# A change to a kernel

A Trainium2 kernel in raw Bass. Each change is traced through the code before it is run; then its result is given, and at the end why.

## The kernel

This version passes the check below. Parts that the changes do not touch are left out, as marked.

~~~python
from contextlib import ExitStack
import concourse.bass as bass
from concourse import mybir
ALU = mybir.AluOpType
ACT = mybir.ActivationFunctionType
AX = mybir.AxisListType
F32 = mybir.dt.float32
F16 = mybir.dt.float16
P = 128
C = 384
CB = C // P
H = W = 192
GROUPS = 32
GC = C // GROUPS
ROWS = 8
STEPS = H // ROWS
CHUNK = ROWS * W
# ... lines 18 to 24 left out
PAIR = 2 * HC
# ... lines 26 to 30 left out
KL = 13
PAD = KL // 2
KS = 3
TH, TW = 8, 16
TI = H // TH + 1
TJ = W // TW + 1
OI, OJ = H // TH, W // TW
NS, NU = 2, 2
HALF_ROWS = TH // 2
HP = P // 2
XW = TJ * TW
GRP = 16
NG = C // GRP
JX = NU * TW + TW - 1
TCH = TI * GRP * TJ
TIP = 26
BAND = P // GRP
NBAND = OI // BAND
RUN = TW * NU * 2
KRUN = NS * TH * RUN
TOP = (TH - 1, HALF_ROWS - 1)
JR = TOP[0] + KL
ETAPS = KL - (TH + 1)
# ... lines 54 to 57 left out
def at(step, n):
    return isinstance(step, int) and step == n
def address(eng, elements, size=4):
    if not isinstance(elements, int):
        eng.compute_val(elements * size)
    return elements
def group_affine(nc, tag, stats, member, mean, rstd):
    with ExitStack() as ctx:
        def sb(name, shape):
            return ctx.enter_context(nc.sbuf_tensor(f"{tag}_{name}", shape, F32))
        def sem(name):
            return ctx.enter_context(nc.semaphore(f"{tag}_{name}"))
# ... lines 70 to 98 left out
        def _(dve):
# ... lines 100 to 106 left out
            for b in range(CB):
                V.bn_aggr(chan[:, b, :], stats[:, b, :, :].rearrange("p n s -> p (n s)")).then_inc(chan_ready, 1)
# ... lines 109 to 116 left out
def stage_statistics(nc, x3, stats, wT, whi, wlo, w_large, w_small, norms, kern, scale, shift, ident, place, member, ahead):
    XBUFS = 4
    REC = CHUNK // 512
    with ExitStack() as ctx:
        xs = ctx.enter_context(nc.sbuf_tensor("st_x", [P, XBUFS, CB, CHUNK], F32))
        x_in = [ctx.enter_context(nc.semaphore(f"st_x_in{i}")) for i in range(XBUFS)]
        x_used = ctx.enter_context(nc.semaphore("st_x_used"))
        def sb(name, shape):
            return ctx.enter_context(nc.sbuf_tensor(f"st_{name}", shape, F32))
        def sem(name):
            return ctx.enter_context(nc.semaphore(f"st_{name}"))
# ... lines 128 to 133 left out
        made, placed = sem("made"), sem("placed")
# ... lines 135 to 139 left out
        def _(sp):
# ... lines 141 to 148 left out
            with sp.Fori(1, STEPS // XBUFS) as r:
                for i in range(XBUFS):
                    address(sp, (r * XBUFS + i) * CHUNK)
                    sp.wait_ge(x_used, r * XBUFS + i - XBUFS + 1)
                    sp.dma_start(xs[:, i], src[:, :, bass.ds((r * XBUFS + i) * CHUNK, CHUNK)]).then_inc(x_in[i], 16)
            ahead.first_load(sp)
        @block.gpsimd
        def _(gp):
            nc.gpsimd.memset(ident[:, :], 0.0).then_inc(made, 1)
            gp.wait_ge(made, 1)
            nc.gpsimd.affine_select(ident[:, :], ident[:, :], [[-1, P]], ALU.not_equal, 1.0,
                                    base=0, channel_multiplier=1).then_inc(made, 1)
            nc.gpsimd.memset(member[:, :, :], 1.0 / GC).then_inc(made, 1)
            nc.gpsimd.memset(place[:, :], 0.0).then_inc(placed, 1)
            gp.wait_ge(placed, 1)
            nc.gpsimd.affine_select(place[:, :], place[:, :], [[-1, 2 * P]], ALU.not_equal, 1.0,
                                    base=P // 2, channel_multiplier=1).then_inc(placed, 1)
            gp.wait_ge(made, 3)
            for b in range(CB):
                view = member[:, b, :].rearrange("p (g k) -> p g k", k=GC)
                nc.gpsimd.affine_select(view, view, [[-GC, GROUPS], [0, GC]], ALU.is_ge, 0.0,
                                        base=b * P, channel_multiplier=1).then_inc(made, 1)
            gp.wait_ge(made, 3 + CB)
            for b in range(CB):
                view = member[:, b, :].rearrange("p (g k) -> p g k", k=GC)
                nc.gpsimd.affine_select(view, view, [[GC, GROUPS], [0, GC]], ALU.is_ge, 0.0,
                                        base=GC - 1 - b * P, channel_multiplier=-1).then_inc(made, 1)
            gp.wait_ge(made, 3 + 2 * CB)
# ... lines 177 to 185 left out
        def _(dve):
# ... lines 187 to 214 left out
            mid = KL // 2
# ... lines 216 to 222 left out
def qkv_start(nc, ctx, x3, b_qkv, w_dw, b_dw, temp, scales, tq, av):
    def sb(name, shape):
        return ctx.enter_context(nc.sbuf_tensor(f"qk_{name}", shape, F32))
# ... lines 226 to 229 left out
    c_in = ctx.enter_context(nc.semaphore("qk_c_in"))
    x_in = [ctx.enter_context(nc.semaphore(f"qk_x_in{b}")) for b in range(CB)]
# ... lines 232 to 243 left out
    def load(sp, t, b):
        sp.dma_start(xf[:, b], src[:, b, bass.ds(t * CHUNK, CHUNK)]).then_inc(x_in[b], 16)
# ... lines 246 to 252 left out
def stage_qkv(nc, start, whi, wlo, mean, rstd, ident, kern, inv_norm, v_dram, toep_dram, edge_dram, gram):
# ... lines 254 to 272 left out
    with ExitStack() as ctx:
        def sb(name, shape, dt=F32):
            return ctx.enter_context(nc.sbuf_tensor(f"qk_{name}", shape, dt))
        def ps(name, shape):
            return ctx.enter_context(nc.psum_tensor(f"qk_{name}", shape, F32))
        def sem(name):
            return ctx.enter_context(nc.semaphore(f"qk_{name}"))
# ... lines 280 to 323 left out
        def wait_taps(eng, u, o, k=ROUND):
            eng.wait_ge(taps_done, tap_index(u, o, k) + 1)
        def run(eng, step):
            for t in range(2):
                step(t, t % 2)
            with eng.Fori(1, UNITS // 2 - 1) as i:
                step(i * 2, 0, True)
                step(i * 2 + 1, 1, True)
            for t in range(UNITS - 2, UNITS + 1):
                step(t, t % 2)
        @block.sync
        def _(sp):
# ... lines 336 to 345 left out
            for b in range(CB):
                for h, lo, n in ((0, 0, TOP[0]), (1, 0, TOP[1]), (1, TOP[1] + KL, JR - TOP[1] - KL)):
                    sp.dma_start(toep_dram[b * P:(b + 1) * P, h, :, lo * RUN:(lo + n) * RUN],
                                 blank[:, 0:n * RUN].unsqueeze(1).broadcast_to([P, TW, n * RUN])).then_inc(blank_out, 16)
            def step(t, par, inner=False):
                def store(i):
# ... lines 352 to 355 left out
                    sp.dma_start(vdst[:, i, bass.ds(u * UX, n)], dw[:, ring(up, QK + i), 0:n]).then_inc(v_out[i], 16)
# ... lines 357 to 384 left out
            for b in range(CB):
                sp.wait_ge(late_out[b], 16 * NU * TW)
# ... lines 387 to 390 left out
        def _(act):
# ... lines 392 to 398 left out
            def high(t, par, half, b):
                act.wait_ge(norm_ready, t * CB + b + 1)
                if not (isinstance(t, int) and t < 2 * HALF):
                    act.wait_ge(qkv_done, (t - half) // 2 * SLOTS - SLOTS if isinstance(t, int)
                                else (t - half) * (SLOTS // 2) - SLOTS)
                nc.scalar.activation(xhi[:, par, half, b], xf[:, b], ACT.Copy).then_inc(hi_ready, 1)
            def bands(ix, n):
                b, part = n // 2, n % 2
                if part == 0 and not at(ix, 0):
                    act.wait_ge(band_out[b], ix * 16)
                window = bass.AP(padw, (b * 2 + part) * KL * JX + ix,
# ... lines 410 to 412 left out
                if part == 1:
                    act.wait_ge(band_made, ix * (2 * CB) + n + 1)
                    v = toep_dram[b * P:(b + 1) * P, 0, bass.ds(ix, 1), TOP[0] * RUN:JR * RUN].rearrange("p a n -> p (a n)")
                    act.dma_start(bass.AP(v.tensor, v.offset, [[2 * TW * JR * RUN, P], [TW * JR * RUN - (TOP[0] - TOP[1]) * RUN, 2],
                                                               [1, KL * RUN]]),
                                  band[:, b].rearrange("p j x u a -> p (j x u a)").unsqueeze(1)
                                  .broadcast_to([P, 2, KL * RUN])).then_inc(band_out[b], 16)
# ... lines 420 to 441 left out
            def turned(u, par, o):
# ... lines 443 to 456 left out
                nc.scalar.activation(dw[:, ring(par, o), 0:n], dw[:, ring(par, o), 0:n], ACT.Square,
                                     accum_out=nrm[:, o, bass.ds(u, 1)]).then_inc(sq_done, 1)
# ... lines 459 to 500 left out
            for b in range(CB):
                act.wait_ge(band_out[b], 16 * TW)
# ... lines 503 to 505 left out
        def _(gp):
# ... lines 507 to 512 left out
            gp.wait_ge(pad_made, 1)
            for b in range(CB):
                inside = [padw[:, b, k, :, TW - 1:TW - 1 + KL] for k in range(2)]
                G.tensor_copy(inside[0], kern[:, b]).then_inc(pad_made, 1)
                gp.wait_ge(pad_made, 2 + 2 * b)
# ... lines 518 to 520 left out
            gp.wait_ge(pad_made, 1 + 2 * CB)
            def late_taps(ix):
                for b in range(CB):
                    if not at(ix, 0):
                        gp.wait_ge(late_out[b], ix * (16 * NU))
                    for part in range(2):
                        window = bass.AP(padw, (b * 2 + part) * KL * JX + (KL - ETAPS) * JX + ix,
                                         [[CB * 2 * KL * JX, P], [TW, NU], [JX, ETAPS], [1, TW]])
                        G.tensor_copy(late[:, b, :, 0:ETAPS, :, part], window).then_inc(late_made, 1)
# ... lines 530 to 533 left out
        def _(dve):
# ... lines 535 to 540 left out
            def low(t, par, half, b):
                dve.wait_ge(hi_ready, t * CB + b + 1)
                if not (isinstance(t, int) and t < 2 * HALF):
                    dve.wait_ge(qkv_done, (t - half) // 2 * SLOTS - SLOTS if isinstance(t, int)
# ... lines 545 to 622 left out
            def step(t, par, inner=False):
                live, prev = inner or t < UNITS, inner or t >= 1
                for s in range(SLOTS if live else SPILL):
                    if live:
                        if s < JPO and s % 2 == 0:
                            pe.wait_ge(lo_ready, (t * 2 + s // 2) * CB + CB)
                        if not at(t, 0) or s >= NQB:
                            pe.wait_ge(max_done, t * SLOTS + s - NQB + 1)
                        o, j = s // JPO, s % JPO
                        for h in range(2):
                            n = 0
                            for b in range(CB):
                                for w, x in ((whi, xhi), (whi, xlo), (wlo, xhi)):
                                    at_row = (j % 2 * 2 + h) * 2 * W
                                    ins = nc.tensor.matmul(qbank[s % NQB][:, h, 0:2 * W], w[:, b, o * P:(o + 1) * P],
                                                           x[:, par, j // 2, b, at_row:at_row + 2 * W],
                                                           start=n == 0, stop=n == CB * PASSES - 1)
                                    n += 1
                        ins.then_inc(qkv_done, 1)
                        if s % JPO == 3 and s >= 15:
                            transposes(t, par, (s - 15) // JPO)
                    if prev and s in GRAM_AT:
                        grams(t - 1, *GRAM_AT[s])
            run(pe, step)
def stage_attention(nc, gram, inv_norm, place, tq, av, ident, pt, project):
# ... lines 648 to 650 left out
    with ExitStack() as ctx:
        def sb(name, shape):
            return ctx.enter_context(nc.sbuf_tensor(f"at_{name}", shape, F32))
        def ps(name):
            return ctx.enter_context(nc.psum_tensor(f"at_{name}", [P, 512], F32))
        def sem(name):
            return ctx.enter_context(nc.semaphore(f"at_{name}"))
# ... lines 658 to 664 left out
        top = sb("top", [PAIR, NPAIR, TOPK[1] // 8 + 1, 8])
# ... lines 666 to 683 left out
        def _(gp):
            nc.gpsimd.memset(half[:, :], 1.0).then_inc(halves, 1)
            gp.wait_ge(halves, 1)
# ... lines 687 to 705 left out
        def _(dve):
# ... lines 707 to 782 left out
            for b, n in ((0, 1), (2, 3)):
                dve.wait_ge(placed, n)
                lo, hi = max(0, (b * P // PAIR) * PAIR), min(C, ((b * P + P - 1) // PAIR + 1) * PAIR)
                V.tensor_copy(pt[:, b, lo:hi], obank[b][:, lo:hi]).then_inc(moved, 1)
# ... lines 787 to 806 left out
def project_start(nc, ctx, x3, v_dram, wpT, b_proj, bp):
    def sb(name, shape, dt=F32):
        return ctx.enter_context(nc.sbuf_tensor(f"pr_{name}", shape, dt))
    def sem(name):
        return ctx.enter_context(nc.semaphore(f"pr_{name}"))
    vb = sb("vb", [P, 2, CB, PX])
    xb = sb("xb", [P, 2, CB, CHUNK])
    x1 = sb("x1", [P, 2, CB, TJ, TW, TH])
# ... lines 815 to 820 left out
    def load(sp, t, par):
        sp.dma_start(vb[:, par], vsrc[:, :, bass.ds(t * PX + PW, PX)]).then_inc(v_in[par], 16)
        sp.dma_start(xb[:, par], src[:, :, bass.ds(t * CHUNK, CHUNK)]).then_inc(x_in[par], 16)
# ... lines 824 to 828 left out
    def padding(gp):
        flat = x1[:, :, :, :, :, :].rearrange("p r b j x y -> p (r b) (j x y)")
        nc.gpsimd.memset(flat[:, :, 0:PAD * TH], 0.0).then_inc(zeroed, 1)
        nc.gpsimd.memset(flat[:, :, (PAD + W) * TH:XW * TH], 0.0).then_inc(zeroed, 1)
        nc.gpsimd.memset(flat[:, 0:CB, PAD * TH:(PAD + W) * TH].rearrange("p b (x y) -> p b x y", y=TH)[:, :, :, 0:PAD],
# ... lines 834 to 839 left out
def stage_project(nc, start, pt, ident, stats, patch_dram, toep_dram, member, kern, scale, shift, bp, conv):
    NTR = 4
    runs = [(b, j, min(NTR, TJ - j)) for b in range(CB) for j in range(0, TJ, NTR)]
    NRUN = len(runs)
    RPB = NRUN // CB
    FIRST_REC, REC = 1, 3
    need = [sorted({c // P for h in range(HEADS) if h * HC < (o + 1) * P and (h + 1) * HC > o * P
                    for c in (h * HC, (h + 1) * HC - 1)}) for o in range(CB)]
    with ExitStack() as ctx:
        def sb(name, shape, dt=F32):
            return ctx.enter_context(nc.sbuf_tensor(f"pr_{name}", shape, dt))
        def sem(name):
            return ctx.enter_context(nc.semaphore(f"pr_{name}"))
# ... lines 853 to 891 stand in the diff
            with eng.Fori(head // 2, tail // 2) as i:
                step(i * 2, 0, True)
                step(i * 2 + 1, 1, True)
            for t in range(tail, STEPS + 1):
                step(t, t % 2)
        @block.sync
        def _(sp):
# ... lines 899 to 909 stand in the diff
                    if inner:
                        sp.compute_val(t * CB + CB)
                    sp.wait_ge(att_done, t * CB + CB)
                    sp.wait_ge(x1_done, t * CB + CB)
                    start.load(sp, t + 2, par)
# ... lines 915 to 928 stand in the diff
            nc.gpsimd.memset(padr[:, :, :, :], 0.0).then_inc(pad_zero, 1)
            make(gp, "pool", nc.gpsimd.tensor_copy)
        AVG_AT, VAR_AT, ROOT_AT = 7, 10, 10
        ORDER = ("A0", "T0", "A1", "T1", "A2", "T2", "T3", "Y0", "T4", "Y1", "Y2", "T5", "Y3", "T6", "Y4", "T7",
# ... lines 933 to 969 stand in the diff
            def add(par, b, buf, y, row, n):
                out = x1[:, buf, b].rearrange("p j x y -> p (j x) y")[:, PAD:PAD + W, row:row + 2 * n - 1:2]
                x = xb[:, par, b, :].rearrange("p (y x c) -> p y x c", x=PW, c=2)[:, y:y + 2 * n - 1:2]
                low = ybank[b][:, y // 2 * PW:(y // 2 + n) * PW].rearrange("p (y x) -> p y x", y=n)
                return nc.vector.tensor_tensor(out.rearrange("p (x c) y -> p y x c", c=2), x,
                                               low.unsqueeze(3).broadcast_to([P, n, PW, 2]), ALU.add)
            def record(n, b, pixels):
                return nc.vector.bn_stats(stats[:, b, bass.ds(n, 1), :].rearrange("p a s -> p (a s)"), pixels)
            def step(t, par, inner=False):
                if inner or t < STEPS:
                    dve.wait_ge(x_in[par], (t // 2) * 16 + 16 if isinstance(t, int) else (t - par) * 8 + 16)
                    for b in range(CB):
                        if inner or t >= 1:
                            dve.wait_ge(tr_done, t * NRUN - NRUN + (b + 1) * RPB)
                            dve.wait_ge(st_done, t * CB - CB + b + 1)
                        dve.wait_ge(proj_done, t * CB + b + 1)
                        for r in range(2):
                            add(par, b, par, r, PAD + r, 1)
                            ins = add(par, b, 1 - par, 2 + r, r, PAD // 2)
                        ins.then_inc(x1_done, 1)
                        dve.wait_ge(x1_done, t * CB + b + 1)
                        flat = x1[:, par, b].rearrange("p j x y -> p (j x) y")[:, PAD:PAD + W, :]
                        if at(t, 0):
                            ins = record(0, b, flat[:, :, PAD:TH])
                        else:
                            for k in range(REC):
                                ins = record(t * REC - REC + FIRST_REC + k, b,
                                             flat[:, k * W // REC:(k + 1) * W // REC, :].rearrange("p x y -> p (x y)"))
                        ins.then_inc(st_done, 1)
            run(dve, step)
            for b in range(CB):
                flat = x1[:, STEPS % 2, b].rearrange("p j x y -> p (j x) y")[:, PAD:PAD + W, :]
                for k in range(REC):
                    ins = record(STEPS * REC - REC + FIRST_REC + k, b, flat[:, k * W // REC:(k + 1) * W // REC, 0:PAD])
            ins.then_inc(st_done, 1)
            dve.wait_ge(st_done, STEPS * CB + 1)
# ... lines 1006 to 1012 left out
            for b in range(CB):
                V.bn_aggr(chan[:, b, :], stats[:, b, :, :].rearrange("p n s -> p (n s)")).then_inc(chan_ready, 1)
# ... lines 1015 to 1017 left out
            dve.wait_ge(conv.masked, 6)
            side = conv.side
# ... lines 1020 to 1038 left out
            V.tensor_tensor(parts[1], kern[:, :, mid, :], parts[0], ALU.subtract).then_inc(pad_ready, 1)
# ... lines 1040 to 1042 left out
            for k in range(2):
                dve.wait_ge(spread, k + 1)
                V.tensor_copy(conv.cst[:, :, k], wide[k][:, 0:C]).then_inc(cst_ready, 1)
        @block.tensor
        def _(pe):
            pe.wait_ge(c_in, 32)
            def patches(t, par, n):
                b, j0, k = runs[n]
                if n % RPB == 0:
                    pe.wait_ge(x1_done, STEPS * CB if at(t, STEPS) else t * CB + b + 1)
                if not (at(t, 0) and n < 2):
# ... lines 1054 to 1058 left out
            def step(t, par, inner=False):
                for kind, n in ((w[0], int(w[1:])) for w in ORDER):
                    if kind == "T" and (inner or t >= 1):
                        patches(t - 1, 1 - par, n)
                    elif kind == "A" and (inner or t < STEPS):
                        if n == 0:
                            pe.wait_ge(v_in[par], (t // 2) * 16 + 16 if isinstance(t, int) else (t - par) * 8 + 16)
                        if inner or t >= 1:
                            pe.wait_ge(gelu_done, t * CB - CB + n + 1)
                        for k, b in enumerate(need[n]):
                            ins = nc.tensor.matmul(abank[n][:, 0:PX], pt[:, b, n * P:(n + 1) * P], vb[:, par, b, :],
                                                   start=k == 0, stop=k == len(need[n]) - 1)
                        ins.then_inc(att_done, 1)
                    elif kind == "Y" and (inner or t < STEPS):
                        o, b = n // CB, n % CB
                        if n == 0:
                            pe.wait_ge(gelu_done, t * CB + CB)
                        if b == 0 and (inner or t >= 1):
                            pe.wait_ge(x1_done, t * CB - CB + o + 1)
                        ins = nc.tensor.matmul(ybank[o][:, 0:PX], wp[:, b, o * P:(o + 1) * P], ge[:, b, :],
                                               start=b == 0, stop=b == CB - 1)
                        if b == CB - 1:
                            ins.then_inc(proj_done, 1)
            def averages(bank, values, done):
# ... lines 1083 to 1086 left out
                ins.then_inc(done, 1)
            run(pe, step)
            for n in range(NRUN):
# ... lines 1090 to 1093 left out
                    pe.wait_ge(dev_ready, 1)
                    averages(var, lambda b: dev[:, b:b + 1], var_done)
                patches(STEPS, STEPS % 2, n)
            pe.wait_ge(per_ready, 1)
            for k in range(3):
                for b in range(CB):
# ... lines 1100 to 1106 stand in the diff
    raw = sb("raw", [P, 2, TI, GRP, TJ])
    cst = sb("cst", [P, C, 3])
    side = sb("side", [P, 4])
    colsel = sb("colsel", [P, 2])
# ... lines 1111 to 1125 stand in the diff
    def masks(gp):
        G = nc.gpsimd
        G.memset(colsel[:, :], 1.0).then_inc(masked, 1)
        G.memset(rowsel[:, :], 1.0).then_inc(masked, 1)
        gp.wait_ge(masked, 2)
        G.affine_select(colsel[:, :], colsel[:, :], [[-HP, 2]], ALU.is_ge, 0.0,
                        base=-PAD * HALF_ROWS, channel_multiplier=1).then_inc(masked, 1)
        G.affine_select(rowsel[:, :], rowsel[:, :], [[-HALF_ROWS, TW]], ALU.is_ge, 0.0,
                        base=-HP - (PAD - HALF_ROWS), channel_multiplier=1).then_inc(masked, 1)
        gp.wait_ge(masked, 4)
        G.affine_select(colsel[:, :], colsel[:, :], [[HP, 2]], ALU.is_ge, 0.0,
                        base=HP - 1, channel_multiplier=-1).then_inc(masked, 1)
        G.affine_select(rowsel[:, :], rowsel[:, :], [[HALF_ROWS, TW]], ALU.is_ge, 0.0,
                        base=HP + HALF_ROWS - 1, channel_multiplier=-1).then_inc(masked, 1)
# ... lines 1140 to 1145 stand in the diff
    NTOEP = start.NTOEP
    NPC = 4
    CPP = GRP // NPC
    NCB = 4
    NBB = 3
    TPB = 4
    FILLS = NBAND * OJ // TPB
    NPIX = OI * OJ
    EI = TI - NS
    with ExitStack() as ctx:
        def sb(name, shape, dt=F32):
            return ctx.enter_context(nc.sbuf_tensor(f"cv_{name}", shape, dt))
        def sem(name):
            return ctx.enter_context(nc.semaphore(f"cv_{name}"))
        raw, cst, side, raw_in, sent = start.raw, start.cst, start.side, start.raw_in, start.sent
        toep = sb("toep", [P, NTOEP, KRUN], F16)
        norm = sb("norm", [P, 2, CPP, TJ, TI])
        hi = sb("hi", [P, GRP, TJ, TIP], F16)
        lo = sb("lo", [P, GRP, TJ, TIP], F16)
        hi_next = sb("hi_next", [P, GRP, TJ, OI], F16)
        lo_next = sb("lo_next", [P, GRP, TJ, OI], F16)
        hi_last = sb("hi_last", [P, GRP, OJ, OI], F16)
        lo_last = sb("lo_last", [P, GRP, OJ, OI], F16)
        late = sb("late", [P, GRP, 2, ERUN], F16)
        res = sb("res", [P, 2, NBAND, OJ, GRP, BAND])
        rows = sb("rows", [P, NBAND, TH, W])
# ... lines 1172 to 1174 left out
        toep_in = [sem(f"toep_in{i}") for i in range(NTOEP)]
# ... lines 1176 to 1180 left out
                                                     sem("rows_done"))
        out_done = [sem(f"out_done{i}") for i in range(NBAND)]
        block = ctx.enter_context(nc.Block())
        shift = [(s, u) for s in range(NS) for u in range(NU)]
        def part_of(q):
            return slice(q * CPP, (q + 1) * CPP)
# ... lines 1187 to 1203 stand in the diff
                address(sp, ch * (TW * JR * RUN), 2)
                if not isinstance(g, int) or ch >= NTOEP:
                    sp.wait_ge(conv_done, ch - NTOEP + 1)
                v = toep_dram[bass.ds(ch, 1)].rearrange("a h i n -> (a h i) n")
                sp.dma_start(toep[:, c % NTOEP, :],
                             bass.AP(v.tensor, v.offset, [[JR * RUN, 2 * TW], [RUN, HALF_ROWS], [1, KRUN]])).then_inc(
                                 toep_in[c % NTOEP], 16)
            def load_late(g, q):
                first = g * GRP + q * CPP
                address(sp, first * (P * ERUN), 2)
                sp.dma_start(late[:, part_of(q), 0, :],
# ... lines 1215 to 1233 stand in the diff
                        if at(g, 0) and c == 0:
                            sp.wait_ge(late_zero, 1)
                        if at(g, 0) and c < NPC:
                            load_late(0, c)
                        if c in LATE_AT:
# ... lines 1239 to 1248 stand in the diff
            SPLIT_AT = {3: 0, 7: 1, 11: 2}
            LAST_AT = {4: 0, 8: 1, 12: 2}
            def store(g, bd):
                act.wait_ge(rows_done, g * FILLS + (bd + 1) * (FILLS // NBAND))
                act.dma_start(out3[bass.ds(g * GRP, GRP), bd * BAND * TH * W:(bd + 1) * BAND * TH * W]
                              .rearrange("c (t n) -> c t n", t=BAND),
                              rows[:, bd].rearrange("p y x -> p (y x)")).then_inc(out_done[bd], 16)
            def split(g, q):
                act.wait_ge(edge_done, g * NPC + q + 1)
                free(act, g, q)
                nc.scalar.activation(hi[:, part_of(q), :, 0:TI].rearrange("p c j i -> p (c j) i"),
                                     norm[:, q % 2].rearrange("p c j i -> p (c j) i"), ACT.Copy).then_inc(hi_done, 1)
            def last_high(g, q):
                act.wait_ge(hi_done, g * NPC + q + 1)
                for u in range(NU):
                    ins = nc.scalar.activation(hi_last[u * HP:(u + 1) * HP, part_of(q), :, 0:EI],
                                               hi[0:HP, part_of(q), u:u + OJ, NS:TI], ACT.Copy)
# ... lines 1266 to 1269 left out
            def step(g, par, inner=False):
                if not inner and g >= NG:
                    for bd in range(NBAND):
                        store(g - 1, bd)
                    return
                split(g, NPC - 1)
                if inner or g >= 2:
                    act.wait_ge(back_done, g * FILLS - FILLS)
                for c in range(GRP):
                    if (inner or g >= 1) and c in STORE_AT:
                        store(g - 1, STORE_AT.index(c))
                    act.wait_ge(conv_done, g * GRP + c + 1)
                    nc.scalar.activation(res[:, par, :, :, c, :],
                                         cbank[c % NCB][:, 0:NPIX].rearrange("p (j b i) -> p b j i", b=NBAND, j=OJ),
                                         ACT.Identity, bias=cst[:, bass.ds(g * GRP + c, 1), 2], scale=UNSCALE).then_inc(res_done, 1)
                    if c == 0:
                        last_high(g, NPC - 1)
                    if c in SPLIT_AT and (inner or g + 1 < NG):
                        split(g + 1, SPLIT_AT[c])
                    if c in LAST_AT and (inner or g + 1 < NG):
                        last_high(g + 1, LAST_AT[c])
            run(act, step, tail=NG - 2)
            for bd in range(NBAND):
                act.wait_ge(out_done[bd], 16 * NG)
        @block.vector
        def _(dve):
            V = nc.vector
            PARTS = CPP + 1
            def normalise(g, par, q):
                if q == 0:
                    dve.wait_ge(raw_in[par], (g // 2 + 1) * (32 * start.NPART) if isinstance(g, int)
# ... lines 1301 to 1323 left out
            def next_rows(g, q):
                V.tensor_copy(hi_next[:, part_of(q)], hi[:, part_of(q), :, 1:1 + OI]).then_inc(hi_next_done, 1)
                dve.wait_ge(lo_done, g * NPC + q + 1)
                V.tensor_copy(lo_next[:, part_of(q)], lo[:, part_of(q), :, 1:1 + OI]).then_inc(lo_next_done, 1)
# ... lines 1328 to 1353 left out
            def step(g, par, inner=False):
                back = inner or g >= 1
                live = inner or g < NG
                more = inner or g + 1 < NG
                for kind, n in ((w[0], int(w[1:])) for w in (FIRST if at(g, 0) else ORDER)):
                    if kind == "B" and back:
                        bring(g - 1, n)
                    elif kind == "N" and more:
                        normalise(g + 1, 1 - par, n)
                    elif kind == "L" and n == NPC - 1 and live:
                        split(g, n)
                    elif kind == "L" and n < NPC - 1 and more:
                        split(g + 1, n)
            run(dve, step, tail=NG - 2)
        @block.tensor
        def _(pe):
            FIRST_BACK = 2
            def back(g, par, n):
                if not (at(g, 0) and n < NBB):
# ... lines 1373 to 1378 left out
            def channel(g, c):
                bank = cbank[c % NCB]
                taps = toep[:, c % NTOEP, :].rearrange("p (s m v) -> p s v m", s=NS, m=P)
                few = late[:, c].rearrange("p r (m v) -> p v (r m)", v=2)
                whole = bank[:, 0:NPIX].rearrange("p (j i) -> p j i", j=OJ)
                for u in range(NU):
                    for k, (part, x) in enumerate(((0, hi), (0, lo), (1, hi))):
                        nc.tensor.matmul(whole, taps[:, 0, u * 2 + part], x[:, c, u:u + OJ, 0:OI],
                                         start=u == 0 and k == 0, stop=False, skip_group_check=True)
                for part, x in ((0, hi_last), (0, lo_last), (1, hi_last)):
                    nc.tensor.matmul(whole[:, :, 0:EI], few[:, part], x[:, c, :, 0:EI], start=False, stop=False, skip_group_check=True)
                for u in range(NU):
                    for k, (part, x) in enumerate(((0, hi_next), (0, lo_next), (1, hi_next))):
                        ins = nc.tensor.matmul(whole, taps[:, 1, u * 2 + part], x[:, c, u:u + OJ, :],
                                               start=False, stop=u == NU - 1 and k == 2, skip_group_check=True)
                ins.then_inc(conv_done, 1)
            def step(g, par, inner=False):
                live = inner or g < NG
                for c in range(GRP):
                    if live:
                        q = c // CPP
                        if c % CPP == 0:
                            for ready in (hi_next_done, lo_next_done, hi_last_done, lo_last_done):
                                pe.wait_ge(ready, g * NPC + q + 1)
                            pe.wait_ge(late_in[q], g * 16 + 16)
                        pe.wait_ge(toep_in[c % NTOEP], g * (16 * GRP // NTOEP) + 16 * (c // NTOEP + 1))
                        if inner or g >= 1 or c >= NCB:
                            pe.wait_ge(res_done, g * GRP + c - NCB + 1)
                        channel(g, c)
                    f = c - FIRST_BACK
                    if (inner or g >= 1) and 0 <= f < FILLS:
                        if f == 0:
                            pe.wait_ge(res_done, g * GRP)
                        back(g - 1, 1 - par, f)
            run(pe, step)
def mk_conv_kernel(nc, a, out):
# ... lines 1415 to 1421 stand in the diff
        def sb(name, shape):
            return ctx.enter_context(nc.sbuf_tensor(name, shape, F32))
        ident = sb("ident", [P, P])
        place = sb("place", [P, 2 * P])
        inv_norm = sb("inv_norm", [P, 2 * CB])
# ... lines 1427 to 1430 left out
        kern = sb("kern", [P, CB, KL, KL])
        scale, shift = sb("scale", [P, 3, CB]), sb("shift", [P, 3, CB])
        REC0, REC1 = STEPS * (CHUNK // 512), STEPS * 3 + 1
        norms = [a[f"{n}_{k}"] for k in "lsi" for n in "gbmv"]
        with ExitStack() as gram_bank:
            gram = gram_bank.enter_context(nc.psum_tensor("gram", [P, 512], F32))
            with (nc.sbuf_tensor("whi", [P, CB, 3 * C], F16) as whi, nc.sbuf_tensor("wlo", [P, CB, 3 * C], F16) as wlo):
                with ExitStack() as first:
                    qkv = qkv_start(nc, first, x3, a["b_qkv"], a["w_dw"], a["b_dw"], a["temperature"],
                                    [a[f"a{n}"] for n in range(1, 5)], tq, av)
                    with nc.sbuf_tensor("stats0", [P, CB, REC0, 6], F32) as stats:
                        stage_statistics(nc, x3, stats, a["w_qkv_T"], whi, wlo, a["w_large"], a["w_small"], norms,
                                         kern, scale, shift, ident, place, member, qkv)
# ... lines 1444 to 1450 stand in the diff
                stage_attention(nc, gram, inv_norm, place, tq, av, ident, pt, project)
                gram_bank.close()
                stage_project(nc, project, pt, ident, stats, patch_dram, toep_dram, member, kern, scale, shift, bp, conv)
        stage_depthwise(nc, conv, toep_dram, edge_dram, ident, out3)
def kernel(**inputs):
    import numpy as np
    import concourse.bacc as bacc
    from concourse import mybir as mb
# ... lines 1459 to 1461 left out
    for name, value in inputs.items():
# ... lines 1463 to 1468 left out
        handles[short] = nc.dram_tensor(f"in_{short}", value.shape, mb.dt.from_np(value.dtype), kind="ExternalInput").ap()
    out = nc.dram_tensor("out_0", (1, C, H, W), F32, kind="ExternalOutput").ap()
# ... lines 1471 to 1473 left out
~~~

## The check

Each version is built for the chip and then run in the instruction-level simulator with its race detector on. The run must end, and the outputs must be finite and agree with the reference within bounds. A version can fail by a data race, a semaphore race, a deadlock, NaN or inf, wrong values, a read of memory that it has not written, or a refusal by the build. The simulator fills memory that was never written with NaN and refuses most reads of bytes that still belong to an earlier tile.

## Change 1, to the kernel above

~~~diff
--- before.py
+++ after.py
@@ -853,39 +853,32 @@
         vb, xb, x1, wp, c_in, zeroed = start.vb, start.xb, start.x1, start.wp, start.c_in, start.zeroed
         v_in, x_in = start.v_in, start.x_in
         ge = sb("ge", [P, CB, PX])
-        turned = sb("turned", [P, CB, P, TJ])
+        spare = conv.raw[:, 1].rearrange("p i c j -> p (i c j)")[:, 0:CB * P * TJ]
+        turned = [sb("turned", [P, CB, P, TJ]), spare.rearrange("p (b c j) -> p b c j", b=CB, c=P)]
         abank = [ctx.enter_context(nc.psum_tensor(f"pr_ab{i}", [P, 512], F32)) for i in range(CB)]
         ybank = [ctx.enter_context(nc.psum_tensor(f"pr_yb{i}", [P, 512], F32)) for i in range(CB)]
         tbank = [ctx.enter_context(nc.psum_tensor(f"pr_tb{i}", [P, 512], F32)) for i in range(2)]
         att_done, gelu_done, proj_done = sem("att_done"), sem("gelu_done"), sem("proj_done")
         x1_done, st_done = sem("x1_done"), sem("st_done")
         tr_done, tr_out = sem("tr_done"), sem("tr_out")
-        stored = [sem(f"stored{b}") for b in range(CB)]
+        stored = [[sem(f"stored{k}{b}") for b in range(CB)] for k in range(2)]
         chan = sb("chan", [P, CB, 2])
         mean, dev, std, rstd, eps, small = (sb("mean", [P, CB]), sb("dev", [P, CB]), sb("std", [P, CB]), sb("rstd", [P, CB]),
                                             sb("eps", [P, 1]), sb("small", [P, 1]))
         inv, moved, per = sb("inv", [P, CB]), sb("moved", [P, CB]), sb("per", [P, 3, CB])
-        padr = sb("padr", [P, CB, 2, JX], F16)
-        row = sb("row", [P, CB, TW, TW, NU, 2], F16)
+        padr = conv.padr
         avg, var, wide = abank[0], abank[1], ybank
         link, eps_ready, chan_ready, avg_done, dev_ready, var_done, std_ready = (
             sem("link"), sem("eps_ready"), sem("chan_ready"), sem("avg_done"), sem("dev_ready"), sem("var_done"), sem("std_ready"))
         pad_zero, pad_ready, per_ready, spread, cst_ready = (
             sem("pad_zero"), sem("pad_ready"), sem("per_ready"), sem("spread"), sem("cst_ready"))
-        made = [sem(f"made{b}") for b in range(CB)]
         mid = KL // 2
-        SHARE = {"dve": ((0, 0, 0), (0, 0, 1)), "act": ((0, 1, 0), (1, 0, 0), (1, 0, 1), (1, 1, 0), (2, 0, 0), (2, 0, 1)),
-                 "pool": ((0, 1, 1), (1, 1, 1), (2, 1, 0), (2, 1, 1))}
+        SHARE = {"dve": ((0, 0), (0, 1)), "act": ((1, 0),), "pool": ((1, 1),)}
         block = ctx.enter_context(nc.Block())
         def make(eng, who, copy):
             eng.wait_ge(pad_ready, 1)
-            for b, part, u in SHARE[who]:
-                window = bass.AP(padr, (b * 2 + part) * JX + u * TW, [[CB * 2 * JX, P], [1, TW], [1, TW]])
-                copy(row[:, b, :, :, u, part], window).then_inc(made[b], 1)
-        def send(eng, b, h):
-            eng.wait_ge(made[b], 2 * NU)
-            eng.dma_start(toep_dram[b * P:(b + 1) * P, h, :, (TOP[h] + mid) * RUN:(TOP[h] + mid + 1) * RUN],
-                          row[:, b].rearrange("p i x u a -> p i (x u a)")).then_inc(conv.sent[b], 16)
+            for part, u in SHARE[who]:
+                conv.middle(copy, 0, part, u)
         def run(eng, step, head=2, tail=STEPS):
             for t in range(head):
                 step(t, t % 2)
@@ -899,11 +892,11 @@
             def step(t, par, inner=False):
                 if inner or t >= 1:
                     for b in range(CB):
-                        address(sp, (t - 1) * (GRP * TJ) + b * (P // GRP) * TI * GRP * TJ)
+                        address(sp, (t - 1) * (NG * GRP * TJ) + b * (P // GRP) * GRP * TJ)
                         sp.wait_ge(tr_out, t * NRUN - NRUN + (b + 1) * RPB)
                         sp.dma_start(
-                            patch_dram[:, b * (P // GRP):(b + 1) * (P // GRP), bass.ds(t - 1, 1), :].rearrange("p g a n -> p g (a n)"),
-                            turned[:, b].rearrange("p (g c) j -> p g (c j)", c=GRP)).then_inc(stored[b], 16)
+                            patch_dram[:, bass.ds(t - 1, 1), b * (P // GRP):(b + 1) * (P // GRP), :].rearrange("p a g n -> p (a g n)"),
+                            turned[1 - par][:, b].rearrange("p c j -> p (c j)")).then_inc(stored[1 - par][b], 16)
                 if inner or t + 2 < STEPS:
                     address(sp, (t + 2) * PX + PW)
                     address(sp, (t + 2) * CHUNK)
@@ -915,14 +908,17 @@
             run(sp, step, tail=STEPS - 2)
             for b in range(CB):
                 sp.wait_ge(tr_out, STEPS * NRUN + (b + 1) * RPB)
-                sp.dma_start(patch_dram[:, b * (P // GRP):(b + 1) * (P // GRP), STEPS, :],
-                             turned[:, b].rearrange("p (g c) j -> p g (c j)", c=GRP)).then_inc(stored[b], 16)
-            sp.wait_ge(stored[0], 16 * (STEPS + 1))
+                sp.dma_start(patch_dram[:, STEPS, b * (P // GRP):(b + 1) * (P // GRP), :].rearrange("p g n -> p (g n)"),
+                             turned[STEPS % 2][:, b].rearrange("p c j -> p (c j)")).then_inc(stored[STEPS % 2][b], 16)
+            sp.wait_ge(stored[0][0], 16 * (STEPS // 2 + 1))
+            sp.wait_ge(stored[1][0], 16 * (STEPS // 2))
             conv.first_load(sp)
-            for b in range(CB):
-                send(sp, b, 0)
+            sp.wait_ge(conv.made[0], 2 * NU)
+            for h in range(2):
+                conv.send(sp, 0, h, 0, GRP, conv.sent_first)
             for b in range(1, CB):
-                sp.wait_ge(stored[b], 16 * (STEPS + 1))
+                sp.wait_ge(stored[0][b], 16 * (STEPS // 2 + 1))
+                sp.wait_ge(stored[1][b], 16 * (STEPS // 2))
         @block.gpsimd
         def _(gp):
             conv.masks(gp)
@@ -933,37 +929,35 @@
                  "Y5", "T8", "Y6", "T9", "Y7", "T10", "Y8", "T11")
         @block.scalar
         def _(act):
-            def evacuate(t, n):
+            def evacuate(t, par, n):
                 b, j, k = runs[n]
-                if n % RPB == 0 and not at(t, 0):
-                    act.wait_ge(stored[b], t * 16)
+                if n % RPB == 0 and not (isinstance(t, int) and t < 2):
+                    act.wait_ge(stored[par][b], t // 2 * 16 if isinstance(t, int) else (t - par) * 8)
                 act.wait_ge(tr_done, t * NRUN + n + 1)
-                nc.scalar.activation(turned[:, b, :, j:j + k].rearrange("p c j -> p j c"),
+                nc.scalar.activation(turned[par][:, b, :, j:j + k].rearrange("p c j -> p j c"),
                                      tbank[n % 2][:, 0:k * P].rearrange("p (j c) -> p j c", j=k),
                                      ACT.Copy).then_inc(tr_out, 1)
             def step(t, par, inner=False):
                 for kind, n in ((w[0], int(w[1:])) for w in ORDER):
                     if kind == "T" and (inner or t >= 1):
-                        evacuate(t - 1, n)
+                        evacuate(t - 1, 1 - par, n)
                     elif kind == "A" and (inner or t < STEPS):
                         if n == 0 and (inner or t >= 1):
                             act.wait_ge(proj_done, t * CB)
                         act.wait_ge(att_done, t * CB + n + 1)
                         nc.scalar.activation(ge[:, n, :], abank[n][:, 0:PX], ACT.Gelu).then_inc(gelu_done, 1)
-            run(act, step)
+            run(act, step, head=4)
             for n in range(ROOT_AT):
-                evacuate(STEPS, n)
+                evacuate(STEPS, STEPS % 2, n)
             act.wait_ge(eps_ready, 1)
             nc.scalar.activation(small[:, :], eps[:, :], ACT.Sqrt)
             act.wait_ge(var_done, 1)
             nc.scalar.activation(std[:, :], var[:, 0:CB], ACT.Sqrt, bias=eps[:, :]).then_inc(std_ready, 1)
             for n in range(ROOT_AT, NRUN):
-                evacuate(STEPS, n)
+                evacuate(STEPS, STEPS % 2, n)
             make(act, "act", lambda o, i: nc.scalar.activation(o, i, ACT.Copy))
             act.wait_ge(spread, 3)
             nc.scalar.activation(conv.cst[:, :, 2], wide[2][:, 0:C], ACT.Copy).then_inc(cst_ready, 1)
-            for b in range(CB):
-                send(act, b, 1)
         @block.vector
         def _(dve):
             dve.wait_ge(zeroed, 3)
@@ -1100,7 +1094,7 @@
                     ins = nc.tensor.matmul(wide[k][:, b * P:(b + 1) * P], per[:, k, b:b + 1].broadcast_to([P, P]), ident[:, :],
                                            start=True, stop=True, skip_group_check=True)
                 ins.then_inc(spread, 1)
-def depthwise_start(nc, ctx, patch_dram):
+def depthwise_start(nc, ctx, patch_dram, toep_dram):
     NTOEP = 8
     def sb(name, shape, dt=F32):
         return ctx.enter_context(nc.sbuf_tensor(f"cv_{name}", shape, dt))
@@ -1111,15 +1105,25 @@
     rowsel = sb("rowsel", [P, TW])
     raw_in = [ctx.enter_context(nc.semaphore(f"cv_raw_in{i}")) for i in range(2)]
     masked = ctx.enter_context(nc.semaphore("cv_masked"))
+    padr = sb("padr", [P, CB, 2, JX], F16)
+    row = sb("row", [P, CB, TW, TW, NU, 2], F16)
+    made = [ctx.enter_context(nc.semaphore(f"cv_made{b}")) for b in range(CB)]
+    sent_first = ctx.enter_context(nc.semaphore("cv_sent_first"))
     sent = [ctx.enter_context(nc.semaphore(f"cv_sent{b}")) for b in range(CB)]
     PITCH = NG * TI * GRP * TJ
-    NPART = 5
-    TPP = TI // NPART
+    mid = KL // 2
+    NPART = HALF_ROWS
     def load_part(sp, g, par, k):
         for h in range(2):
-            v = patch_dram[h * HALF_ROWS:h * HALF_ROWS + 1, bass.ds(g, 1), k * TPP:(k + 1) * TPP, :].rearrange("p a i n -> p (a i n)")
-            sp.dma_start(raw[h * HP:(h + 1) * HP, par, k * TPP:(k + 1) * TPP].rearrange("p i c j -> p (i c j)"),
-                         bass.AP(v.tensor, v.offset, [[TH * PITCH, TW], [PITCH, HALF_ROWS], [1, TPP * GRP * TJ]])).then_inc(raw_in[par], 16)
+            v = patch_dram[h * HALF_ROWS + k:h * HALF_ROWS + k + 1, 0, bass.ds(g, 1), :].rearrange("p a n -> p (a n)")
+            sp.dma_start(raw[h * HP + k:(h + 1) * HP:HALF_ROWS, par].rearrange("p i c j -> p i (c j)"),
+                         bass.AP(v.tensor, v.offset, [[TH * PITCH, TW], [NG * GRP * TJ, TI], [1, GRP * TJ]])).then_inc(raw_in[par], 16)
+    def middle(copy, b, part, u):
+        window = bass.AP(padr, (b * 2 + part) * JX + u * TW, [[CB * 2 * JX, P], [1, TW], [1, TW]])
+        copy(row[:, b, :, :, u, part], window).then_inc(made[b], 1)
+    def send(eng, b, h, lo, hi, done):
+        eng.dma_start(toep_dram[b * P + lo:b * P + hi, h, :, (TOP[h] + mid) * RUN:(TOP[h] + mid + 1) * RUN],
+                      row[lo:hi, b].rearrange("p i x u a -> p i (x u a)")).then_inc(done, 16)
     def first_load(sp):
         for k in range(NPART):
             load_part(sp, 0, 0, k)
@@ -1140,6 +1144,7 @@
     start = Shared()
     start.raw, start.cst, start.side, start.colsel, start.rowsel = raw, cst, side, colsel, rowsel
     start.raw_in, start.masked, start.sent, start.NTOEP = raw_in, masked, sent, NTOEP
+    start.padr, start.made, start.sent_first, start.middle, start.send = padr, made, sent_first, middle, send
     start.load_part, start.first_load, start.masks, start.NPART = load_part, first_load, masks, NPART
     return start
 def stage_depthwise(nc, start, toep_dram, edge_dram, ident, out3):
@@ -1187,17 +1192,17 @@
         def free(eng, g, q):
             if not at(g, 0):
                 eng.wait_ge(conv_done, g * GRP - GRP + (q + 1) * CPP)
-        def run(eng, step, tail=NG):
-            step(0, 0)
-            step(1, 1)
-            with eng.Fori(1, tail // 2) as i:
+        def run(eng, step, head=2, tail=NG):
+            for g in range(head):
+                step(g, g % 2)
+            with eng.Fori(head // 2, tail // 2) as i:
                 step(i * 2, 0, True)
                 step(i * 2 + 1, 1, True)
             for g in range(tail, NG + 1):
                 step(g, g % 2)
         @block.sync
         def _(sp):
-            PART_AT = (8, 9, 10, 12, 13)
+            PART_AT = (8, 9, 11, 13)
             LATE_AT = {NTOEP + 3: (1, 0), NTOEP + 7: (1, 1), 3: (0, 2), 7: (0, 3)}
             def load_taps(g, c):
                 ch = g * GRP + c
@@ -1215,19 +1220,21 @@
                              edge_dram[bass.ds(first, CPP)].rearrange("c u x y n -> (u x y) c n")).then_inc(late_in[q], 16)
             def step(g, par, inner=False):
                 for c in range(GRP):
-                    if at(g, 0) and c == 2:
+                    if at(g, 0) and c == NTOEP:
                         for k in range(start.NPART):
                             start.load_part(sp, 1, 1, k)
                     if c in PART_AT and (inner or g + 2 < NG):
                         k = PART_AT.index(c)
-                        address(sp, (g + 2) * (TI * GRP * TJ) + k * (TI // start.NPART * GRP * TJ))
+                        address(sp, (g + 2) * (GRP * TJ) + k * (TI * NG * GRP * TJ))
                         if k == 0:
                             sp.wait_ge(edge_done, g * NPC + NPC)
                         start.load_part(sp, g + 2, par, k)
                     if inner or g < NG:
                         if at(g, 0) and c == 0:
+                            sp.wait_ge(start.sent_first, 32)
+                        if at(g, 1) and c == 0:
                             sp.wait_ge(sent[0], 32)
-                        if at(g, 1) and c == 0:
+                        if at(g, 3) and c == 0:
                             sp.wait_ge(sent[1], 32)
                             sp.wait_ge(sent[2], 32)
                         load_taps(g, c)
@@ -1239,10 +1246,19 @@
                             ahead, q = LATE_AT[c]
                             if (inner or g + ahead < NG) and not (at(g, 0) and ahead == 0):
                                 load_late(g + ahead, q)
-            run(sp, step, tail=NG - 2)
+            run(sp, step, head=4, tail=NG - 2)
         @block.gpsimd
         def _(gp):
             nc.gpsimd.memset(late[:, :, 1, :], 0.0).then_inc(late_zero, 1)
+            for h in range(2):
+                start.send(gp, 0, h, GRP, P, sent[0])
+            for b in range(1, CB):
+                for part in range(2):
+                    for u in range(NU):
+                        start.middle(nc.gpsimd.tensor_copy, b, part, u)
+                gp.wait_ge(start.made[b], 2 * NU)
+                for h in range(2):
+                    start.send(gp, b, h, 0, P, sent[b])
         @block.scalar
         def _(act):
             STORE_AT = (7, 10, 13)
@@ -1415,7 +1431,7 @@
     x3 = a["x"].rearrange("a c h w -> (a c) (h w)")
     out3 = out.rearrange("a c h w -> (a c) (h w)")
     v_dram = nc.dram_tensor("v_scratch", [C, VROWS * PW], F32).ap()
-    patch_dram = nc.dram_tensor("patch_scratch", [P, NG, TI, GRP * TJ], F32).ap()
+    patch_dram = nc.dram_tensor("patch_scratch", [P, TI, NG, GRP * TJ], F32).ap()
     toep_dram = nc.dram_tensor("toeplitz_scratch", [C, 2, TW, JR * RUN], F16).ap()
     edge_dram = nc.dram_tensor("toeplitz_edge_scratch", [C, NU, TW, HALF_ROWS, ERUN], F16).ap()
     with ExitStack() as ctx:
@@ -1444,7 +1460,7 @@
                         group_affine(nc, "g0", stats, member, mean, rstd)
                     stage_qkv(nc, qkv, whi, wlo, mean, rstd, ident, kern, inv_norm, v_dram, toep_dram, edge_dram, gram)
             stats = sb("stats1", [P, CB, REC1, 6])
-            conv = depthwise_start(nc, ctx, patch_dram)
+            conv = depthwise_start(nc, ctx, patch_dram, toep_dram)
             with ExitStack() as inner:
                 pt = inner.enter_context(nc.sbuf_tensor("pt", [P, CB, C], F32))
                 project = project_start(nc, inner, x3, v_dram, a["w_proj_T"], a["b_proj"], bp)
~~~

### Trace

1. Hunks in order.
- stage_project buffers: `turned` becomes two buffers, the second over `conv.raw[:, 1]`. `stored` becomes [2][CB]. `padr`, `row` and `made` move to `conv`, and SHARE covers only b=0.
- sp store: new patch_dram layout and the parity buffer.
- sp tail: new `stored` waits, then a send of 16 channels on `sent_first`.
- act: `evacuate` gains par, `run` gets head=4, and its sends are gone.
- depthwise_start: adds `padr`, `row`, `made`, `sent_first`, `middle` and `send`. `load_part` is strided by 4 partitions and NPART is 4.
- depthwise sync: PART_AT, the position of load 1, the sent waits and head=4.
- depthwise gpsimd: middles for b=1,2 and sends.
- mk_conv_kernel: patch_dram is [P, TI, NG, 208] and toep_dram is passed.

2. Does the spare fit in raw? `raw[:, 1]` holds TI*GRP*TJ = 25*16*13 = 5200 floats, and the spare takes 3*128*13 = 4992. The reshape (b c j) is exact. `first_load` writes `raw[:, 0]` only. `load_part(sp, 1, 1, k)` comes in the next stage, after sp has waited on `stored[1][0]` and `stored[1][b]` for b=1,2. All reads of the spare are over by then.

3. `stored` counts. Stores run t=0..24, 13 even and 12 odd. The waits are 16*(24//2+1) = 208 and 16*12 = 192, which match. `evacuate(t)` waits `t // 2 * 16`: t=2 needs 16 (store 0) and t=3 needs 16 (store 1). In the loop from i=2, step 4 evacuates t=3, par 1: (3-1)*8 = 16. Step 5 evacuates t=4: 32, stores 0 and 2. Last, t=23 needs 176 (stores 1..21, eleven) and t=24 needs 192 (stores 0..22, twelve). No two stores of one semaphore are in flight together, since act refills only after the full count and sp waits on tr_out.

4. Store addresses. Partition row offset is (t-1)*(24*208) + b*8*208, and the destination is 8*208 = 1664 contiguous elements. The source is 128*13 = 1664 in order (g c) j. The final store at index 24 is inside TI=25. `turned[1 - par]` agrees with `evacuate(t - 1, 1 - par, n)`.

5. `load_part`. Source base row is h*4+k, step TH*PITCH over 16, then 25 steps of 4992 elements and 208 contiguous. The destination slice from h*64+k by 4 has 16 partitions, so partition h*64+4x+k receives row 8x+4h+k, the layout of the old nest. Only dim 0 steps partitions, which is where a DMA takes them from. Dim sizes 16, 25, 208 match. Counts: 2 DMAs times 4 parts times 16 = 128 = 32*NPART, the printed wait. PART_AT has four entries.

6. First load of g=0 needs group 0 only, which is in block b=0, and both parities of `stored[·][0]` are complete. Stores of b=1,2 may still fly, but they write groups 8 and up, so the elements are disjoint.

7. Does moving load 1 to c==8 stall? It stands before `load_taps(0, 8)` and its conv_done wait of 1. The PE needs only taps 0..7 and group 0 data to give conv_done 1. The edge_done wait of 4 concerns group 0, loaded earlier. No cycle shows.

8. `made[0]`: dve two, act one, pool one, so sp's wait of 4 is exact. sp then sends channels 0..15 with two increments of 16, and depthwise waits 32 before tap 0. gpsimd sends rows 16..127 of b=0 with no wait of its own on `made[0]`. What orders dve and act writes of `row` before it? sp has waited for all four before its block ends, and the blocks themselves must order: `pt` is written by DVE in attention under that stage's own `moved`, and PE reads it in project with no such wait. gpsimd therefore starts after sp.

9. b=1,2 in depthwise: Pool reads `padr`, for which it waited `pad_ready` in `make`. Each block gives 4 increments, then `gp.wait_ge(start.made[b], 2 * NU)` precedes the DMA. The data is F16 to F16, so no cast. Group 1 begins after `sent[0]` 32, and channel 128 belongs to group 8 while `sent[1]` and `sent[2]` are taken at g=3. Head=4 keeps g=3 a Python int. The windows keep the old strides 282, 1, 1.

10. SBUF space. `padr` (3*2*47*2 = 564) and `row` (3*16*16*2*2*2 = 6144) used to die with project. They now live in ctx through depthwise: 6708 bytes more. Is that stage full? Bytes per partition: raw 41600, cst 4608, side/colsel/rowsel 88, toep 8*1024*2 = 16384, norm 10400, hi and lo 21632, hi_next and lo_next 19968, hi_last and lo_last 18432, res 36864, rows 18432. `late` has ERUN 128, since `few` must give (r m) = 128 with v=2: 16*2*128*2 = 8192. Sum: 196600.

11. Outer tensors alive then: ident 512, place 1024, inv_norm 24, kern 2028, scale and shift 72, stats1 3*73*6*4 = 5256, member 3*384*4 = 4608 (used from statistics to project, so it must be outer). Sum 13524. Before the change this gives 210124. The Trainium skill's SBUF page gives 224 KiB less 16 KiB of descriptor scratch, that is 212992. The old version fits with 2868 to spare, less small hidden tensors such as mean and rstd.

12. After: 210124 + 6708 = 216832, over 212992 by 3840 bytes. Does anything shrink in depthwise? No: toep, norm, res and rows are unchanged, and the saving from the spare is in project only. Project itself is about 186 KB by the visible shapes and fits. The lines constructing nc are left out, so a smaller scratch cannot be excluded. These gpsimd DMAs would use that scratch.

13. Weighing. Counts, addresses, orders and operands close. The riskiest new access is gpsimd's unwaited read of `row[16:128, 0]`, closed by `sp.wait_ge(conv.made[0], 2 * NU)` and the block boundary. The remaining fault is allocation: with the standard 208 KiB, one of the last tensors of stage_depthwise finds no room and the build stops. The forecast is a refusal for space, with a real chance of a pass if the hidden construction leaves more SBUF.

Verdict before the run: the build refuses it (chance of passing: 36 in 100).

### Result

The version was refused by the build.

~~~text
AssertionError: ran out of SBUF while allocating tensor cv_rows (dt.float32[128, 3, 8, 192]); need 18432B, have 14112B (base=215232, top=229344)
  line 1487, in kernel: mk_conv_kernel(nc, handles, out)
  line 1470, in mk_conv_kernel: stage_depthwise(nc, conv, toep_dram, edge_dram, ident, out3)
  line 1176, in stage_depthwise: rows = sb("rows", [P, NBAND, TH, W])
  line 1162, in sb: return ctx.enter_context(nc.sbuf_tensor(f"cv_{name}", shape, dt))
~~~

## Trying a fix

Steps 10 to 12 found this: `padr` and `row` now live into depthwise, so `cv_rows` needs 18432 bytes and has 14112, short by 4320. Moving `stats1`, 5256 bytes and unused by `stage_depthwise`, into `inner` supplies the room and keeps the background sends.

~~~diff
--- before.py
+++ after.py
@@ -1460,7 +1460,7 @@
                         group_affine(nc, "g0", stats, member, mean, rstd)
                     stage_qkv(nc, qkv, whi, wlo, mean, rstd, ident, kern, inv_norm, v_dram, toep_dram, edge_dram, gram)
-            stats = sb("stats1", [P, CB, REC1, 6])
             conv = depthwise_start(nc, ctx, patch_dram, toep_dram)
             with ExitStack() as inner:
+                stats = inner.enter_context(nc.sbuf_tensor("stats1", [P, CB, REC1, 6], F32))
                 pt = inner.enter_context(nc.sbuf_tensor("pt", [P, CB, C], F32))
                 project = project_start(nc, inner, x3, v_dram, a["w_proj_T"], a["b_proj"], bp)
~~~

With `stats1` released at the end of `inner`, `cv_rows` has about 19368 bytes for its 18432, and the total of the project stage is unchanged. Its last readers, the `bn_aggr` calls, end with the project block, as do the readers of `pt`. About 936 bytes remain for any left-out allocation after `rows`. The main risk is a second fault that the refusal hid, in the strided loads or the sends from Pool; the trace found none. Chance of passing: 77 in 100.

The patched version passed the check.

The run confirms that the patch cures the refusal: `cv_rows` and what follows it now fit, and the patched version passes. It was not run on a chip. It takes back no part of the change, adds no wait and gives up no overlap. The spare of about 936 bytes is arithmetic that the pass does not measure. No other printed place needs mending.

## Why change 1 failed

The rule is the allocator's, as its message shows: a tensor must fit in what the tensors still open leave per partition. Before the change, `padr` and `row` were allocated in `stage_project` and freed with it. That left room in `stage_depthwise` although `stats1`, which this stage does not use, stayed open on the outer stack.

On a chip. The build refuses this version, so no program exists and nothing reaches a chip.

The trace in hindsight. The forecast was right, and steps 10 to 12 decided it. Their total is 3840 bytes over 212992, where the message gives 4320. Part of the other 480 is small tensors in left-out lines, and 32 bytes of it is a top that stands 32 bytes below 224 KiB. Step 12's "Project itself is about 186 KB" rests on sizes not printed. Step 8's block boundary, and its count of the DVE `make`, rest on left-out lines. Step 11's outer place for `member` is inferred. The result settles the doubt about a smaller scratch: the space ran out. The patched version leaves the ordering, counts and layouts of the other steps unchanged, and its pass supports them in the simulator.

To carry over. When a change moves buffers from one stage's scope to an outer one, add up in bytes every later stage that now runs with them alive, including outer tensors that stage no longer uses.
